# A change to a kernel

A Trainium2 kernel in Tile for eight cores. Each change is traced through the code before it is run; then its result is given, and at the end why.

## The reference

~~~python
import numpy as np
import jax
import jax.numpy as jnp
def _softmax(x, axis=-1):
    return jax.nn.softmax(x, axis=axis)
def _gelu(x):
    return jax.nn.gelu(x, approximate=True)
def _silu(x):
    return jax.nn.silu(x)
def _sigmoid(x):
    return jax.nn.sigmoid(x)
def _layernorm(x, axis=-1, eps=1e-05):
    m = jnp.mean(x, axis=axis, keepdims=True)
    v = jnp.var(x, axis=axis, keepdims=True)
    return (x - m) / jnp.sqrt(v + eps)
def _scatter_add(tgt, idx, src, axis=0):
    return tgt.at[idx].add(src)
def _segment_sum(src, seg, n):
    return jax.ops.segment_sum(src, seg, n)
kernel_name = 'mk_adj_resnorm_d2_adj_r2_f4ddbf'
def setup_float32(seed: int=0):
    np.random.seed(seed)
    _w = jnp.asarray
    def _rec_inputs():
        import jax
        import jax.numpy as jnp
        _gk = jax.random.key(0)
        x = -0.000125 + 0.9999 * jax.random.normal(jax.random.fold_in(_gk, 1), (128, 128, 128), jnp.float32)
        _a = jax.random.bernoulli(jax.random.fold_in(_gk, 2), 0.0625, (128, 128))
        _a = jnp.logical_or(_a, jnp.swapaxes(_a, -1, -2))
        _a = jnp.logical_or(_a, jnp.eye(128, dtype=bool))
        _af = _a.astype(jnp.float32)
        _af = _af * jax.random.uniform(jax.random.fold_in(_gk, 3), (128, 128), jnp.float32, 0.05, 0.000488281)
        adj = _af
        return (x, adj)
    x, adj = _rec_inputs()
    def _L0_gnn_setup():
        import jax, jax.numpy as jnp
        import numpy as np
        B, T, D, H = (64, 1024, 128, 128)
        MAX_SKIP = 4
        def _lstm_last(Wih, Whh, bih, bhh, xs):
            N, _, Hd = xs.shape
            bias = bih + bhh
            def step(carry, x_t):
                h, c = carry
                g = x_t @ Wih.T + h @ Whh.T + bias
                i, f, gg, o = jnp.split(g, 4, axis=-1)
                c = jax.nn.sigmoid(f) * c + jax.nn.sigmoid(i) * jnp.tanh(gg)
                h = jax.nn.sigmoid(o) * jnp.tanh(c)
                return ((h, c), None)
            init = (jnp.zeros((N, Hd), xs.dtype), jnp.zeros((N, Hd), xs.dtype))
            (h_last, _), _ = jax.lax.scan(step, init, jnp.swapaxes(xs, 0, 1))
            return h_last
        key = jax.random.key(0)
        ks = jax.random.split(key, 8)
        s = 0.05
        x = jax.random.normal(ks[0], (B, T, D), jnp.float32)
        adj = jax.random.uniform(ks[1], (T, T), jnp.float32) / T
        Wg0 = jax.random.normal(ks[2], (D, H), jnp.float32) * s
        bg0 = jnp.zeros((H,), jnp.float32)
        Wg1 = jax.random.normal(ks[3], (H, H), jnp.float32) * s
        bg1 = jnp.zeros((H,), jnp.float32)
        Wih = jax.random.normal(ks[4], (MAX_SKIP, 4 * H, H), jnp.float32) * s
        Whh = jax.random.normal(ks[5], (MAX_SKIP, 4 * H, H), jnp.float32) * s
        bih = jax.random.normal(ks[6], (MAX_SKIP, 4 * H), jnp.float32) * s
        bhh = jax.random.normal(ks[7], (MAX_SKIP, 4 * H), jnp.float32) * s
        return dict(x=x, adj=adj, Wg0=Wg0, bg0=bg0, Wg1=Wg1, bg1=bg1, Wih=Wih, Whh=Whh, bih=bih, bhh=bhh)
    _L0_gnn_all = _L0_gnn_setup()
    _L0_gnn_in = {k: v for k, v in _L0_gnn_all.items() if k in ('Wg0', 'bg0', 'Wg1', 'bg1', 'Wih', 'Whh', 'bih', 'bhh')}
    del _L0_gnn_all
    def _L1_gnn_setup():
        import jax, jax.numpy as jnp
        import numpy as np
        B, N, IN_DIM, OUT_DIM, H = (2, 2048, 128, 128, 4)
        HEAD_DIM = OUT_DIM // H
        EDGE_P = 0.01
        key = jax.random.key(0)
        k1, k2, k3 = jax.random.split(key, 3)
        h = jax.random.normal(k1, (B, N, IN_DIM), dtype=jnp.float32)
        W = jax.random.normal(k2, (IN_DIM, 3 * OUT_DIM), dtype=jnp.float32) / np.sqrt(IN_DIM)
        adj = (jax.random.uniform(k3, (N, N)) < EDGE_P).astype(jnp.float32)
        adj = jnp.maximum(adj, jnp.eye(N, dtype=jnp.float32))
        return {'h': h, 'W': W, 'adj': adj}
    _L1_gnn_all = _L1_gnn_setup()
    _L1_gnn_in = {k: v for k, v in _L1_gnn_all.items() if k in ('W',)}
    del _L1_gnn_all
    return {'x': x, 'adj': adj, 'L0_gnn_Wg0': _L0_gnn_in['Wg0'], 'L0_gnn_bg0': _L0_gnn_in['bg0'], 'L0_gnn_Wg1': _L0_gnn_in['Wg1'], 'L0_gnn_bg1': _L0_gnn_in['bg1'], 'L0_gnn_Wih': _L0_gnn_in['Wih'], 'L0_gnn_Whh': _L0_gnn_in['Whh'], 'L0_gnn_bih': _L0_gnn_in['bih'], 'L0_gnn_bhh': _L0_gnn_in['bhh'], 'L1_gnn_W': _L1_gnn_in['W']}
def reference_float32(x, adj, L0_gnn_Wg0, L0_gnn_bg0, L0_gnn_Wg1, L0_gnn_bg1, L0_gnn_Wih, L0_gnn_Whh, L0_gnn_bih, L0_gnn_bhh, L1_gnn_W):
    import jax
    import jax.numpy as jnp
    def _L0_gnn_ref(x, adj, Wg0, bg0, Wg1, bg1, Wih, Whh, bih, bhh):
        import jax, jax.numpy as jnp
        import numpy as np
        B, T, D, H = (64, 1024, 128, 128)
        MAX_SKIP = 4
        def _lstm_last(Wih, Whh, bih, bhh, xs):
            N, _, Hd = xs.shape
            bias = bih + bhh
            def step(carry, x_t):
                h, c = carry
                g = x_t @ Wih.T + h @ Whh.T + bias
                i, f, gg, o = jnp.split(g, 4, axis=-1)
                c = jax.nn.sigmoid(f) * c + jax.nn.sigmoid(i) * jnp.tanh(gg)
                h = jax.nn.sigmoid(o) * jnp.tanh(c)
                return ((h, c), None)
            init = (jnp.zeros((N, Hd), xs.dtype), jnp.zeros((N, Hd), xs.dtype))
            (h_last, _), _ = jax.lax.scan(step, init, jnp.swapaxes(xs, 0, 1))
            return h_last
        h = jax.nn.relu(jnp.einsum('ts,bsh->bth', adj, x @ Wg0 + bg0))
        h = jax.nn.relu(jnp.einsum('ts,bsh->bth', adj, h @ Wg1 + bg1))
        Bv, Tv, Hd = h.shape
        for p in range(1, MAX_SKIP + 1):
            nw = Tv // p
            wins = h[:, :nw * p, :].reshape(Bv * nw, p, Hd)
            last = _lstm_last(Wih[p - 1], Whh[p - 1], bih[p - 1], bhh[p - 1], wins)
            idx = jnp.arange(nw) * p + (p - 1)
            h = h.at[:, idx, :].set(last.reshape(Bv, nw, Hd))
        return h
    def _L1_gnn_ref(h, W, adj):
        import jax, jax.numpy as jnp
        import numpy as np
        B, N, IN_DIM, OUT_DIM, H = (2, 2048, 128, 128, 4)
        HEAD_DIM = OUT_DIM // H
        EDGE_P = 0.01
        Bn, Nn, _ = h.shape
        qkv = h @ W
        qkv = qkv.reshape(Bn, Nn, 3, H, HEAD_DIM).transpose(2, 0, 3, 1, 4)
        q, k, v = (qkv[0], qkv[1], qkv[2])
        mask = jnp.where(adj == 0, -jnp.inf, 0.0)
        scores = jnp.einsum('bhid,bhjd->bhij', q, k) / np.sqrt(HEAD_DIM) + mask
        attn = jax.nn.softmax(scores, axis=-1)
        out = jnp.einsum('bhij,bhjd->bhid', attn, v)
        return out.transpose(0, 2, 1, 3).reshape(Bn, Nn, OUT_DIM)
    x = _layernorm(x + _L0_gnn_ref(x, adj, L0_gnn_Wg0, L0_gnn_bg0, L0_gnn_Wg1, L0_gnn_bg1, L0_gnn_Wih, L0_gnn_Whh, L0_gnn_bih, L0_gnn_bhh), axis=-1)
    x = _layernorm(x + _L1_gnn_ref(x, L1_gnn_W, adj), axis=-1)
    return x
_drawn_inputs = setup_float32
def setup_float32(seed=0):
    import zlib
    import numpy as np
    out = dict(_drawn_inputs(seed))
    spreads = {'L0_gnn_bg0': (0.0, 0.8), 'L0_gnn_bg1': (0.0, 0.8)}
    factors = {'L0_gnn_Wg0': 8.0, 'L0_gnn_Wg1': 8.0, 'L0_gnn_Wih': 7.589, 'L0_gnn_Whh': 8.0}
    for name, (base, spread) in spreads.items():
        noise = np.random.default_rng([zlib.crc32(name.encode()), seed]).standard_normal(out[name].shape)
        drawn = base * np.exp(spread * noise) if base else spread * noise
        out[name] = jnp.asarray(drawn.astype(out[name].dtype))
    for name, factor in factors.items():
        out[name] = (out[name] * factor).astype(out[name].dtype)
    return out
def setup_inputs():
    return {k: jnp.asarray(v).astype(jnp.bfloat16) for k, v in setup_float32(0).items()}
def reference(**inputs):
    out = reference_float32(**{k: v.astype(jnp.float32) for k, v in inputs.items()})
    return jax.tree.map(lambda v: v.astype(jnp.bfloat16), out)
~~~

## The kernel

This version passes the check below. Parts that the changes do not touch are left out, as marked.

~~~python
from contextlib import ExitStack
import concourse.bass as bass
from concourse import mybir
from concourse.kernels.custom_comms.operand import get_peer_info
from concourse.libnrt import PhysicalAddress, logical_to_physical_core_id
from concourse.masks import make_identity
ACT = mybir.ActivationFunctionType
ALU = mybir.AluOpType
BF = mybir.dt.bfloat16
F32 = mybir.dt.float32
AX = mybir.AxisListType
# ... lines 12 to 39 stand in the diff
def c_act(n, sbuf=False, ptr=False):
    return 51 + 0.8333 * n + (42 if sbuf else 0) + (93 if ptr else 0)
def c_tt(n):
    return 69 + 0.52 * n
def c_dve(n):
    return 69 + 1.042 * n
def c_ts(n):
    return 69 + 0.26 * n
def c_pool_tt(n):
    return 145 + 1.9 * n
def c_pool_ts(n):
    return 160 + 0.8 * n
def c_pe(n):
    return PE_COL * max(64, n)
class Bank:
    def __init__(self, dt, size):
        self.dt, self.size = dt, size
        self.t = None
        self.first = None
        self.users = []
# ... lines 60 to 66 stand in the diff
        self.eng = None
class Plan:
    def __init__(self):
        self.ops = []
        self.writer = {}
# ... lines 72 to 80 stand in the diff
            self.readers.setdefault(k, []).append(o)
        for k in w:
            if k in self.writer:
                o.deps.add(self.writer[k])
# ... lines 85 to 96 left out
    def lat(self, a, b):
# ... lines 98 to 106 left out
    def order(self, nbanks, offset, tol):
        ops = self.ops
        inf = float("inf")
        for o in ops:
            o.ndeps, o.eng, o.est = len(o.deps), None, o.est0
            o.prio = offset.get(o.label, 0.0) - o.bl
            for b in o.banks:
                b.left = len(b.users)
        ready = [o for o in ops if o.ndeps == 0]
# ... lines 116 to 121 stand in the diff
            s2 = min(max(slots[i], slots[i + 1]) for i in range(0, nbanks, 2))
            for o in ready:
                t0 = o.est
                for b in o.banks:
                    if b.first is o:
# ... lines 127 to 133 stand in the diff
            pick = None
            for e, cands in best.items():
                m = min(c[0] for c in cands) + tol
                c = min((c for c in cands if c[0] <= m), key=lambda c: c[1:3])
                if pick is None or c[0] < pick[0]:
                    pick = c
# ... lines 140 to 145 stand in the diff
                        b.slot = min((i for i in range(nbanks) if slots[i] <= st + 0.01), key=lambda i: (slots[i ^ 1] < inf, -slots[i]))
                        slots[b.slot] = inf
                    else:
                        b.slot = max((i for i in range(0, nbanks, 2) if max(slots[i], slots[i + 1]) <= st + 0.01), key=lambda i: max(slots[i], slots[i + 1]))
# ... lines 150 to 162 left out
        return max(o.end for o in ops), sorted(ops, key=lambda o: (o.start, o.idx))
def core_of_rank(arm, r):
    return PhysicalAddress.from_phys(logical_to_physical_core_id(arm.logical - arm.logical % 8 + r, arm.node_id_4), node_id=arm.node_id_4)
def kernel(tc, ins, outs):
# ... lines 167 to 169 left out
    with ExitStack() as es:
        const = es.enter_context(tc.tile_pool(name="const", bufs=1))
        sb = es.enter_context(tc.tile_pool(name="sb", bufs=2))
        ps = es.enter_context(tc.tile_pool(name="ps", bufs=1, space=bass.MemoryType.PSUM))
        pl = Plan()
        ident = const.tile([128, 128], BF, name="ident")
# ... lines 176 to 199 left out
        b8 = const.tile([128, 4, 128], BF, name="b8")
# ... lines 201 to 208 left out
        wqkv = const.tile([128, 384], BF, name="wqkv")
# ... lines 210 to 214 left out
        xp = const.tile([128, 8, 2, 128], BF, name="xp")
# ... lines 216 to 218 left out
        wt = ps.tile([128, 256], F32, name="w", offset=6 * 2048)
        for _ in range(WARM):
# ... lines 221 to 228 stand in the diff
        for _ in range(2):
            nc.tensor.matmul(wt[:], idle[:, 0:128], idle[:], start=True, stop=True)
        nc.vector.tensor_copy(out=adjT[:], in_=pt0[:])
        selc = const.tile([128, 8], F32, name="selc")
        nc.vector.tensor_reduce(out=selc[:], in_=ident[:, :].rearrange("p (h c) -> p c h", h=4)[:, 0:8, :], axis=AX.X, op=ALU.max)
        sel = const.tile([128, 4, 128], BF, name="sel")
        nc.gpsimd.tensor_copy(out=sel[:], in_=selc[:, 0:4].unsqueeze(2).broadcast_to([128, 4, 128]))
# ... lines 236 to 252 stand in the diff
        def bc(ap, n):
            return ap.unsqueeze(1).broadcast_to([128, n, ap.shape[1]])
        evs = [const.tile([128, 8, 2 * 128], BF, name=f"ev{i}") for i in range(8)]
        def bank(dt=F32, size=1):
            return Bank(dt, size)
        def T(b):
            if b.t is None:
                b.t = ps.tile([128, 512 * b.size], b.dt, name="w", offset=b.slot * 2048)
            return b.t
        def eng_copy(e, out_, in_, mul=None):
            if e == "ACT":
                if mul is None:
                    nc.scalar.copy(out=out_, in_=in_)
                else:
                    nc.scalar.mul(out=out_, in_=in_, mul=mul)
            else:
                v = nc.vector if e == "DVE" else nc.gpsimd
                if mul is None:
                    v.tensor_copy(out=out_, in_=in_)
                else:
                    v.tensor_scalar(out=out_, in0=in_, scalar1=mul, scalar2=None, op0=ALU.mult)
        def mm(o, l, r, start, stop):
            nc.tensor.matmul(o, l, r, start=start, stop=stop, skip_group_check=True)
        def EV(n):
            return {"DVE": c_dve(n), "ACT": c_act(n)}
        def EVT(n):
            return {"DVE": c_tt(n), "ACT": c_act(n)}
        wT = {}
        def prep_w(p, nm):
            src = whh[:, p - 1] if nm == "hh" else (wih0[:, 0] if p == 0 else wih[:, p - 1])
# ... lines 283 to 285 left out
            def f1(e):
                for j in range(4):
                    nc.tensor.transpose(T(b)[:, j * 128:(j + 1) * 128], src[:, j, :], ident[:])
            def f2(e):
# ... lines 290 to 296 stand in the diff
            pl.op({"DVE": c_dve(512)} if p >= 1 else EV(512), f2, r=[b], w=[(nm, p)], banks=[b])
        def prep_b():
            b = bank()
# ... lines 300 to 306 stand in the diff
            kcol = const.tile([128, 4], F32, name="kcol")
            ext = const.tile([128, 1, 4, 128], BF, name="ext")
            nc.vector.tensor_tensor(kcol[:], ident[:, 0:4], ident[:, 4:8], op=ALU.add)
# ... lines 310 to 312 left out
        def prep_mask():
            adjpp = const.tile([128, 128], BF, name="adjpp")
            b = bank(BF)
            pl.op({"POOL": c_pool_ts(128)}, lambda e: nc.gpsimd.tensor_copy(out=adjpp[:].rearrange("p (two s) -> p two s", two=2), in_=adjp[:].rearrange("p (s two) -> p two s", two=2)),
                  r=["adjp"], w=["adjpp"])
            pl.op({"PE": c_pe(128)}, lambda e: nc.tensor.transpose(T(b)[:, 0:128], adjpp[:], ident[:]), r=["adjpp"], w=[b], banks=[b])
            def msk(o, i):
                nc.vector.tensor_scalar(out=o[:], in0=i, scalar1=0.0, scalar2=NEG, op0=ALU.is_equal, op1=ALU.mult)
# ... lines 321 to 326 stand in the diff
            W = NB * 128
            b1, b2, b3, b4 = (bank() for i in range(4))
            yT = sb.tile([128, W], BF, name=f"l0a{g}", tag=f"l0a{NB}", bufs=2)
            h1 = sb.tile([128, W], BF, name=f"l0b{g}", tag=f"l0b{NB}", bufs=2)
            zT = sb.tile([128, W], BF, name=f"l0c{g}", tag=f"l0c{NB}", bufs=2)
            hT = const.tile([128, NB, 128], BF, name=f"hT{g}")
            hTs[g] = hT
            def f1(e):
                for b in range(NB):
                    mm(T(b1)[:, b * 128:(b + 1) * 128], xg[:, b, :], adjT[:], b == 0, True)
            def f2(e):
# ... lines 338 to 340 left out
            def f3(e):
# ... lines 342 to 359 left out
        def lstm(g, p):
            hT = hTs[g]
            nw = 128 // p
# ... lines 363 to 369 stand in the diff
                if "t" not in d:
                    d["t"] = sb.tile([128, w], BF, name=f"{tag}{g}", tag=f"{tag}{g}", bufs=bufs)
                return d["t"]
            for s in range(p):
                last = s == p - 1
                gates = [k for k in GO if k != 1 or s > 0]
                xin = hT[:, :, s:nw * p:p]
                K = ("lg", g, p, s)
                lo = 1 - (s > 0)
                Lnx, tht, prt, hpt = ({} for _ in range(4))
                def L(a, b, d=Lcur):
                    return mk(d, "L", 640 * NB, 3)[:, a * N:b * N]
                def L5(d=Lcur):
                    return mk(d, "L", 640 * NB, 3)[:, 0:5 * N].rearrange("q (a n) -> q a n", a=5)
                def cd(d=Lnx):
                    return mk(d, "L", 640 * NB, 3)[:, 0:N]
                def th(d=tht):
                    return mk(d, "th", 128 * NB, 2)[:, 0:N]
                def pr(d=prt):
                    return mk(d, "pr", 128 * NB, 2)[:, 0:2 * N]
                def hp(d=hpt):
                    return mk(d, "hp", 64 * NB, 2)[:, 0:N]
# ... lines 392 to 400 stand in the diff
                def R(k, where=where):
                    b, c = where[k]
                    return T(b)[:, c:c + N]
                for b, d in regs:
# ... lines 405 to 417 stand in the diff
                              r=[("hT", g), ("ih", q)] + (["b8"] if merged else []) + ([("lg", g, p, s - 1, "gates")] if s else []), w=[b], banks=[b])
                    if s > 0:
                        def fh(e, ks=ks, R=R, hprev=hprev):
# ... lines 421 to 464 stand in the diff
                            nc.vector.scalar_tensor_tensor(cd(), pr()[:, 0:N], 0.5, pr()[:, N:2 * N], op0=ALU.mult, op1=ALU.add)
                        else:
                            nc.vector.tensor_tensor(cd(), pr()[:, 0:N], pr()[:, N:2 * N], op=ALU.add)
# ... lines 468 to 486 stand in the diff
            sk = [(key, "st", i) for i in range(n // 2)]
# ... lines 488 to 494 stand in the diff
                    m, r, c = st[:, b // 2, b % 2, 1:2], rs[:, b // 2, b % 2:b % 2 + 1], nb[:, b // 2, b % 2:b % 2 + 1]
                    if e == "ACT":
                        nc.scalar.activation(dst[:, b, :], u[:, b, :], ACT.Identity, scale=r, bias=c)
                    else:
                        v = nc.vector if e == "DVE" else nc.gpsimd
                        v.tensor_scalar(out=dst[:, b, :], in0=u[:, b, :], scalar1=m, scalar2=r, op0=ALU.subtract, op1=ALU.mult)
# ... lines 501 to 557 stand in the diff
                        r = slice(32 * h, 32 * h + 32)
# ... lines 559 to 578 stand in the diff
                    for j in range(2):
                        for h in range(4):
                            r = slice(32 * h, 32 * h + 32)
                            i = h % 2
                            o = T(S2[h // 2])[:, i * 512 + b * 128:i * 512 + (b + 1) * 128]
                            if j == 0:
# ... lines 585 to 603 stand in the diff
                        for h in range(4):
                            o = (par * 4 + h) * 33
                            for b2 in range(2):
                                b = pr * 2 + b2
                                c = b * 128 + par * 64
# ... lines 609 to 615 stand in the diff
                def fu(e, u2=u2, ao=ao, pr=pr):
# ... lines 617 to 625 stand in the diff
                        rank = arm.logical % 8
                        to = get_peer_info(arm.pa, core_of_rank(arm, 0))
                        cc.remote_dma(ev[:, rank, :], ob[:].rearrange("q b d -> q (b d)"), remote_sem=cc.sems[i],
                                      pid=to.peer_pid, routing_id=to.peer_routing_id, dma_engine_mask=to.peer_dma_mask)
                        if rank == 0:
                            inc = sum(get_peer_info(core_of_rank(arm, r), arm.pa).peer_dma_mask.bit_count() for r in range(8))
                            cc.wait_inc(cc.sems[i], inc, acquire=[ev[:]])
                            nc.sync.dma_start(out=ov[i], in_=ev[:])
# ... lines 634 to 636 left out
        pl.label = "l0 0"
        l0(0)
        pl.label = "prep"
# ... lines 640 to 648 left out
        pl.label = "mask"
        prep_mask()
        for g in range(NG):
# ... lines 652 to 663 stand in the diff
            with tc.manual_schedule():
                for o in seq:
                    o.fn(o.eng)
~~~

## The check

Each version is built for the chip and then run in the instruction-level simulator with its race detector on. The run must end, and the outputs must be finite and agree with the reference within bounds. A version can fail by a data race, a semaphore race, a deadlock, NaN or inf, wrong values, a read of memory that it has not written, or a refusal by the build. The simulator fills memory that was never written with NaN and refuses most reads of bytes that still belong to an earlier tile. Tile gives a tile its slot at its first write; tiles of one tag take their slots in the order in which the code first writes them, while other ready work may be reordered; a deadlock over slots is found when the kernel is built. The race detector takes semaphore waits and drains, with what follows from them, as order. Queue order serves between TensorE's matmuls and transposes, except in the row-tile case below; on another engine it does not order a compute instruction's write after an earlier compute instruction's read, whatever the distance. It also counts as data races, when nothing orders them, two engines on one PSUM bank and 32-partition quadrant, reads included; two matmuls from different row tiles of one tiling mode into one bank and quadrant; and two Pool instructions in which different Q7 cores both read or both write the same 16 partitions, the cores being counted from each operand's start partition. A wait on an engine's compute instruction covers its earlier compute instructions. Most reads of SBUF or PSUM bytes last written under another tensor's name are refused, padding included.

## Change 1, to the kernel above

~~~diff
--- before.py
+++ after.py
@@ -12,28 +12,31 @@
 NBS = (4, 4, 4, 4)
 NG = len(NBS)
 B0 = [sum(NBS[:g]) for g in range(NG)]
+TANH = ((3, 4),)
+UNITS = ((0, 0, 4), (1, 0, 4), (2, 0, 4), (3, 0, 4))
 NEG = -1.0e30
 EPS = 1e-5
 GROUPS = [list(range(8))]
-GO = (1, 0, 2, 3)
-POS = {1: 0, 0: 1, 2: 2, 3: 3}
+GO = (1, 0, 3, 2)
+POS = {1: 1, 0: 2, 3: 3, 2: 4}
 PE_COL = 0.515
 LAT = 150.0
 LAT_SAME = 128.0
 HOP = {('PE', 'ACT'): 197.0, ('PE', 'DVE'): 196.0, ('ACT', 'PE'): 163.0, ('DVE', 'PE'): 150.0, ('ACT', 'POOL'): 180.0, ('POOL', 'DVE'): 70.0,
        ('POOL', 'POOL'): 98.0, ('PE', 'PE'): 0.0, ('DVE', 'ACT'): 128.0, ('ACT', 'DVE'): 148.0, ('DVE', 'POOL'): 155.0, ('ACT', 'ACT'): 150.0, ('DVE', 'DVE'): 127.0, ('POOL', 'ACT'): 120.0}
 WARM = 12
+TABLE = 1283.0
 START = 2500.0
 LOADS = {("x", 0): 4100.0, "wg0": 4300.0, "bg0": 5000.0, "wg1": 4500.0, "bg1": 5200.0, ("w", "ih", 0): 4800.0, "b8": 5950.0, ("x", 1): 5950.0,
          ("w", "ih", 1): 7150.0, ("w", "ih", 2): 7150.0, ("w", "ih", 3): 7150.0, ("w", "hh", 1): 8350.0, ("w", "hh", 2): 8350.0,
          ("w", "hh", 3): 8350.0, ("x", 2): 9100.0, ("x", 3): 9800.0, "wqkv": 10100.0, "adjp": 10300.0, "xp": 11800.0}
-TOL = 41.8
+TOL = 0.0
 OFFSET = {
-    "attn 0": 503, "attn 1": 10603, "attn 2": 15874, "attn 3": 36297, "l0 0": -29284, "l0 1": -21156, "l0 2": -14571, "l0 3": 2442,
-    "lstm 0 1": -58920, "lstm 0 2": -6021, "lstm 0 3": 8114, "lstm 0 4": -28355, "lstm 1 1": 11690, "lstm 1 2": 3210, "lstm 1 3": -99056,
-    "lstm 1 4": -16371, "lstm 2 1": -59218, "lstm 2 2": 243736, "lstm 2 3": -7213, "lstm 2 4": 5269, "lstm 3 1": 21537, "lstm 3 2": 54392,
-    "lstm 3 3": -122743, "lstm 3 4": 9695, "mask": 101445, "norm 0": 243, "norm 1": -45132, "norm 2": -106980, "norm 3": 16154, "out 0": -41958,
-    "out 1": 28665, "out 2": -15664, "out 3": -43360, "prep": 6134, "prep 1": -171124, "prep 2": 4858, "prep 3": 1038,
+    "attn 0 0": -583969, "attn 1 1": -97325, "attn 2 2": -38096, "attn 3 3": -58355, "l0 0": -284952, "l0 1": -100085, "l0 2": -141070, "l0 3": 27645,
+    "lstm 0 1": -523096, "lstm 0 2": 135, "lstm 0 3": 16239, "lstm 0 4": -134506, "lstm 1 1": -152843, "lstm 1 2": 21141, "lstm 1 3": -246693,
+    "lstm 1 4": -131042, "lstm 2 1": -453528, "lstm 2 2": 435519, "lstm 2 3": 75845, "lstm 2 4": 59638, "lstm 3 1": -4599, "lstm 3 2": 25670,
+    "lstm 3 3": -428249, "lstm 3 4": -10096, "mask": 472693, "norm 0 0": -16700, "norm 1 1": 129278, "norm 2 2": -54970, "norm 3 3": -256116,
+    "out 0 0": 149656, "out 1 1": -12617, "out 2 2": 16215, "out 3 3": 214523, "prep": -2958, "prep 1": -389579, "prep 2": 206452, "prep 3": -129278,
 }
 def input_shard_spec():
     return {"x": (("core_a", "core_b", "hbm"), None, None)}
@@ -60,7 +63,7 @@
         self.slot = None
         self.left = 0
 class Op:
-    __slots__ = ("engs", "fn", "deps", "succ", "prio", "label", "bl", "banks", "ndeps", "est", "est0", "eng", "start", "end", "idx", "lat")
+    __slots__ = ("engs", "fn", "deps", "succ", "prio", "label", "bl", "banks", "ndeps", "est", "est0", "eng", "start", "end", "idx", "lat", "table")
     def __init__(self, engs, fn, label, est0):
         self.engs, self.fn, self.label, self.est0 = engs, fn, label, est0
         self.deps, self.succ, self.banks = set(), [], []
@@ -72,9 +75,9 @@
         self.readers = {}
         self.label = None
         self.arrive = {}
-    def op(self, engs, fn, r=(), w=(), banks=(), lat=None):
+    def op(self, engs, fn, r=(), w=(), banks=(), lat=None, table=0):
         o = Op(engs, fn, self.label, max([self.arrive.get(k, 0.0) for k in r], default=0.0))
-        o.idx, o.lat = len(self.ops), lat
+        o.idx, o.lat, o.table = len(self.ops), lat, table
         for k in r:
             if k in self.writer:
                 o.deps.add(self.writer[k])
@@ -116,6 +119,7 @@
         free = {"PE": START, "ACT": START, "DVE": START, "POOL": START, "DMA": 0.0}
         slots = [0.0] * nbanks
         done = 0
+        table = 1
         while ready:
             best = {}
             s1 = min(slots)
@@ -127,7 +131,8 @@
                         t0 = max(t0, s1 if b.size == 1 else s2)
                 if t0 == inf:
                     continue
-                fin, e, d = min((max(t0, free[e]) + d, e, d) for e, d in o.engs.items())
+                fin, e, d = min((max(t0, free[e]) + d + (TABLE if o.table not in (0, table) else 0.0), e, d) for e, d in o.engs.items())
+                d += TABLE if o.table not in (0, table) else 0.0
                 best.setdefault(e, []).append((fin - d, o.prio, o.idx, e, d, o))
             if not best:
                 return inf, None
@@ -140,6 +145,7 @@
             st, _, _, e, d, o = pick
             o.eng, o.start, o.end = e, st, st + d
             free[e] = o.end
+            table = o.table or table
             for b in o.banks:
                 if b.first is o:
                     if b.size == 1:
@@ -221,8 +227,8 @@
             nc.tensor.matmul(wt[:], idle[:, 0:128], idle[:], start=True, stop=True)
         ones = const.tile([128, 1], BF, name="ones")
         nc.vector.memset(ones[:], 1.0)
-        half = const.tile([128, 1], BF, name="half")
-        nc.vector.memset(half[:], 0.5)
+        first = const.tile([128, 1], BF, name="first")
+        nc.scalar.activation(first[:], ones[:], ACT.Sigmoid)
         adjT = const.tile([128, 128], BF, name="adjT")
         pt0 = ps.tile([128, 128], BF, name="w", offset=7 * 2048)
         nc.tensor.transpose(pt0[:], adj[:], ident[:])
@@ -236,17 +242,17 @@
         ind = const.tile([128, 4], BF, name="ind")
         for c, k in enumerate(GO):
             nc.vector.tensor_tensor(ind[:, c:c + 1], ident[:, k:k + 1], ident[:, k + 4:k + 5], op=ALU.add)
-        nc.vector.tensor_tensor(ind[:, 2:3], ind[:, 2:3], ind[:, 2:3], op=ALU.add)
-        gsc = const.tile([128, 512], BF, name="gsc")
+        nc.vector.tensor_tensor(ind[:, 3:4], ind[:, 3:4], ind[:, 3:4], op=ALU.add)
+        gsc = const.tile([128, 128], BF, name="gsc")
         nc.vector.memset(gsc[:], 1.0)
-        nc.vector.memset(gsc[:, 256:384], 2.0)
+        nc.vector.memset(gsc[:, 64:96], 2.0)
         nhalf = const.tile([128, 4], F32, name="nhalf")
         nc.gpsimd.memset(nhalf[:], -0.5)
         mask = const.tile([128, 128], BF, name="mask")
         maskT = const.tile([128, 128], BF, name="maskT")
-        mxs = [const.tile([128, 128], BF, name=f"mx{i}") for i in range(NG)]
-        vas = [const.tile([128, NBS[i] * 4, 33], BF, name=f"va{i}") for i in range(NG)]
-        for i in range(NG):
+        mxs = [const.tile([128, 128], BF, name=f"mx{i}") for i in range(len(UNITS))]
+        vas = [const.tile([128, UNITS[i][2] * 4, 33], BF, name=f"va{i}") for i in range(len(UNITS))]
+        for i in range(len(UNITS)):
             nc.gpsimd.memset(mxs[i][:], 0.0)
             nc.gpsimd.memset(vas[i][:, :, 32:33], 1.0)
         bcol = const.tile([128, 4], F32, name="bcol")
@@ -290,7 +296,7 @@
                 src_ = T(b)[:, 0:512].rearrange("i (j q) -> i q j", j=4)
                 dst = t[:].rearrange("i (q j) -> i q j", j=4)
                 if p >= 1:
-                    nc.vector.tensor_tensor(dst, src_, gsc[:].rearrange("i (q j) -> i q j", j=4), op=ALU.mult)
+                    nc.vector.tensor_tensor(dst, src_, gsc[:].unsqueeze(2).broadcast_to([128, 128, 4]), op=ALU.mult)
                 else:
                     eng_copy(e, dst, src_)
             pl.op({"PE": 4 * c_pe(128)}, f1, r=[("w", nm, p)], w=[b], banks=[b])
@@ -300,7 +306,7 @@
             def f1(e):
                 for p in range(1):
                     for k in range(4):
-                        mm(T(b)[:, p * 4 + k:p * 4 + k + 1], ext[:, p, k, :], (ones if k == 2 else half)[:], p == 0 and k == 0, True)
+                        mm(T(b)[:, p * 4 + k:p * 4 + k + 1], ext[:, p, k, :], ones[:], p == 0 and k == 0, True)
             def f0(e):
                 for k in range(4):
                     nc.gpsimd.tensor_scalar(out=ext[:, :, k, :], in0=b8[:, 0:1, :], scalar1=kcol[:, k:k + 1], scalar2=None, op0=ALU.mult)
@@ -321,6 +327,10 @@
             pl.op({"DVE": 110}, lambda e: msk(mask, adjpp[:]), r=["adjpp"], w=["mask"])
             pl.op({"DVE": c_dve(128)}, lambda e: msk(maskT, T(b)[:, 0:128]), r=[b], w=["maskT"], banks=[b])
         hTs, ys = {}, {}
+        sforms = []
+        def sform():
+            sforms.append(("sigmoid", len(sforms)))
+            return sforms[-1]
         def l0(g):
             xg = xs[g]
             NB = NBS[g]
@@ -363,7 +373,7 @@
             NB = NBS[g]
             N = NB * nw
             q = p - 1
-            merged, stt = p >= 2, p >= 3
+            merged, stt = p >= 2, (g, p) in TANH
             TA = ACT.Tanh
             Lcur, hprev = {}, None
             def mk(d, tag, w, bufs):
@@ -392,9 +402,9 @@
                 if p == 1:
                     regs = [(bank(), {k: 0}) for k in gates]
                 elif p == 2:
-                    regs = [(bank(size=2), {0: 1, 2: 512 / N, 3: 512 / N + 1})] if s == 0 else [(bank(size=2), {1: 0, 0: 1, 2: 512 / N, 3: 512 / N + 1})]
+                    regs = [(bank(size=2), {k: POS[k] - 1 for k in gates})]
                 elif p == 3 and s > 0:
-                    regs = [(bank(size=2), {1: 0, 0: 1, 2: 512 / N, 3: 512 / N + 1})]
+                    regs = [(bank(size=2), {1: 0, 0: 1, 3: 2, 2: 512 / N})]
                 else:
                     regs = [(bank(), {k: i for i, k in enumerate(gates)})]
                 where = {k: (b, int(i * N + .5)) for b, d in regs for k, i in d.items()}
@@ -405,13 +415,9 @@
                     ks = list(d)
                     def fx(e, ks=ks, R=R, xin=xin, s=s, b=b):
                         if merged:
-                            if b.size == 2:
-                                for i in range(2):
-                                    a = 1 if i == 0 and s == 0 else 0
-                                    mm(T(b)[:, 512 * i + a * N:512 * i + 2 * N], b8[:, q, :], ind[:, 2 * i + a:2 * i + 2].unsqueeze(2).broadcast_to([128, 2 - a, N]), True, False)
-                            else:
-                                n = len(ks)
-                                mm(T(b)[:, 0:n * N], b8[:, q, :], ind[:, 4 - n:4].unsqueeze(2).broadcast_to([128, n, N]), True, False)
+                            runs = [(0, 0, 3), (512, 3, 4)] if p == 3 and s else ([(512 * i + (i == 0 and s == 0) * N, 2 * i + (i == 0 and s == 0), 2 * i + 2) for i in range(2)] if p == 2 else [(0, 4 - len(ks), 4)])
+                            for c, i, j in runs:
+                                mm(T(b)[:, c:c + (j - i) * N], b8[:, q, :], ind[:, i:j].unsqueeze(2).broadcast_to([128, j - i, N]), True, False)
                         for i, k in enumerate(ks):
                             mm(R(k), wT["ih", q][:, k * 128:(k + 1) * 128], xin, i == 0 and not merged, s == 0)
                     o = pl.op({"PE": len(ks) * (2 if merged else 1) * c_pe(N)}, fx,
@@ -421,44 +427,46 @@
                             for k in ks:
                                 mm(R(k), wT["hh", q][:, k * 128:(k + 1) * 128], hprev["t"][:, 0:N], False, True)
                         pl.op({"PE": len(ks) * c_pe(N)}, fh, r=[("h", g, p, s - 1), ("hh", q)], w=[b], banks=[b])
+                SG = ACT.Sigmoid
                 if merged:
                     b = regs[0][0]
                     n = len(gates)
-                    def fa(e, b=b, n=n, L=L):
-                        if b.size == 2 and n == 3:
-                            nc.scalar.activation(L(2, 5), T(b)[:, N:4 * N], TA, scale=0.5)
-                        elif b.size == 2:
-                            src = T(b)[:].rearrange("q (a n) -> q a n", a=2)[:, :, 0:2 * N]
-                            nc.scalar.activation(L(1, 5).rearrange("q (a n) -> q a n", a=2), src, TA, scale=0.5)
-                        else:
-                            nc.scalar.activation(L(5 - n, 5), T(b)[:, 0:n * N], TA, scale=0.5)
-                    pl.op({"ACT": c_act(n * N)}, fa, r=[b], w=[(K, "gates"), (K, "fi"), (K, "g"), (K, "o")], banks=[b])
-                else:
-                    for k in gates:
+                    g0 = where[gates[0]][1]
+                    def fa(e, b=b, n=n, g0=g0, L=L, a=5 - n, z=5):
+                        z = min(z, a + n)
+                        nc.scalar.activation(L(a, z), T(b)[:, g0:g0 + (z - a) * N], TA if stt else SG, scale=0.5 if stt else 1.0)
+                    def fg(e, L=L, R=R):
+                        nc.scalar.activation(L(4, 5), R(2), TA, scale=0.5)
+                    if stt and where[2][1] == g0 + (n - 1) * N:
+                        pl.op({"ACT": c_act(n * N)}, fa, r=[b], w=[(K, "gates"), (K, "fi"), (K, "g"), (K, "o")], banks=[b])
+                    else:
+                        pl.op({"ACT": c_act((n - 1) * N)}, lambda e, fa=fa: fa(e, z=4), r=[b], w=[(K, "fi"), (K, "o")] + ([] if stt else [sform()]), banks=[b], table=0 if stt else 1)
+                        pl.op({"ACT": c_act(N)}, fg, r=[b], w=[(K, "g"), (K, "gates")], banks=[b])
+                else:
+                    for k in (0, 2, 3):
                         def fa(e, k=k, L=L, R=R):
-                            c = POS[k] + 1
-                            nc.scalar.activation(L(c, c + 1), R(k), TA, scale=1.0 if k == 2 else 0.5, bias=bcol[:, q * 4 + k:q * 4 + k + 1])
-                        key = {0: "fi", 1: "f", 2: "g", 3: "o"}[k]
-                        pl.op({"ACT": c_act(N, ptr=True)}, fa, r=[where[k][0], "bcol"], w=[(K, key)] + ([(K, "gates")] if k == 3 else []), banks=[where[k][0]])
-                def fs(e, a, b, L=L):
-                    v = nc.vector if e == "DVE" else nc.gpsimd
-                    v.tensor_scalar(out=L(a, b), in0=L(a, b), scalar1=0.5, scalar2=0.5, op0=ALU.mult, op1=ALU.add)
-                pl.op({"DVE": c_ts(N), "POOL": c_pool_ts(N)}, lambda e, fs=fs: fs(e, 4, 5), r=[(K, "o")], w=[(K, "so")])
-                if not stt:
-                    a = 1 if s > 0 else 2
-                    pl.op({"DVE": c_ts((3 - a) * N)}, lambda e, a=a, fs=fs: fs(e, a, 3), r=[(K, "fi"), (K, "f")], w=[(K, "sfi")])
+                            nc.scalar.activation(L(POS[k], POS[k] + 1), R(k), TA if k == 2 else SG, bias=bcol[:, q * 4 + k:q * 4 + k + 1])
+                        key = {0: "fi", 2: "g", 3: "o"}[k]
+                        pl.op({"ACT": c_act(N, ptr=True)}, fa, r=[where[k][0], "bcol"], w=[(K, key)] + ([(K, "gates")] if k == 3 else []) + ([] if k == 2 else [sform()]),
+                              banks=[where[k][0]], table=0 if k == 2 else 1)
+                if stt:
+                    def fs(e, L=L):
+                        v = nc.vector if e == "DVE" else nc.gpsimd
+                        v.tensor_scalar(out=L(3, 4), in0=L(3, 4), scalar1=0.5, scalar2=0.5, op0=ALU.mult, op1=ALU.add)
+                    pl.op({"DVE": c_ts(N), "POOL": c_pool_ts(N)}, fs, r=[(K, "o")], w=[(K, "so")])
+                    def gate(o, t, v):
+                        nc.vector.scalar_tensor_tensor(o, t, 1.0, v, op0=ALU.add, op1=ALU.mult)
+                    ok, cost = (K, "so"), c_dve
+                else:
                     def gate(o, t, v):
                         nc.vector.tensor_tensor(o, t, v, op=ALU.mult)
-                    fik, cost = (K, "sfi"), c_tt
-                else:
-                    def gate(o, t, v):
-                        nc.vector.scalar_tensor_tensor(o, t, 1.0, v, op0=ALU.add, op1=ALU.mult)
-                    fik, cost = (K, "fi"), c_dve
+                    ok, cost = (K, "o"), c_tt
+                fik = (K, "fi")
                 if s == 0:
-                    pl.op({"DVE": cost(N)}, lambda e, cd=cd, L=L, gate=gate: gate(cd(), L(2, 3), L(3, 4)),
+                    pl.op({"DVE": cost(N)}, lambda e, cd=cd, L=L, gate=gate: gate(cd(), L(2, 3), L(4, 5)),
                           r=[fik, (K, "g")], w=[("c", g, p, s)])
                 else:
-                    pl.op({"DVE": cost(2 * N)}, lambda e, pr=pr, L5=L5, gate=gate: gate(pr().rearrange("q (a n) -> q a n", a=2), L5()[:, 1:3, :], L5()[:, 0:4:3, :]),
+                    pl.op({"DVE": cost(2 * N)}, lambda e, pr=pr, L5=L5, gate=gate: gate(pr().rearrange("q (a n) -> q a n", a=2), L5()[:, 1:3, :], L5()[:, 0:5:4, :]),
                           r=[fik, (K, "g"), ("c", g, p, s - 1)], w=[(K, "pr")])
                     def fc(e, pr=pr, cd=cd):
                         if stt:
@@ -468,19 +476,20 @@
                     pl.op({"DVE": cost(N)}, fc, r=[(K, "pr")], w=[("c", g, p, s)])
                 pl.op({"ACT": c_act(N, sbuf=True)}, lambda e, th=th, cd=cd: nc.scalar.activation(th(), cd(), TA, scale=0.5 if stt else 1.0), r=[("c", g, p, s)], w=[(K, "th")])
                 if not last:
-                    pl.op({"DVE": c_tt(N)}, lambda e, hp=hp, L=L, th=th: nc.vector.tensor_tensor(hp(), L(4, 5), th(), op=ALU.mult),
-                          r=[(K, "so"), (K, "th")], w=[("h", g, p, s)])
+                    pl.op({"DVE": c_tt(N)}, lambda e, hp=hp, L=L, th=th: nc.vector.tensor_tensor(hp(), L(3, 4), th(), op=ALU.mult),
+                          r=[ok, (K, "th")], w=[("h", g, p, s)])
                     hprev = hpt
                     Lcur = Lnx
                 else:
                     def fw(e, L=L, th=th):
-                        nc.vector.tensor_tensor(hT[:, :, p - 1:nw * p:p], L(4, 5).rearrange("q (b w) -> q b w", b=NB),
+                        nc.vector.tensor_tensor(hT[:, :, p - 1:nw * p:p], L(3, 4).rearrange("q (b w) -> q b w", b=NB),
                                                 th().rearrange("q (b w) -> q b w", b=NB), op=ALU.mult)
-                    pl.op({"DVE": c_tt(N) if p == 1 else c_dve(N)}, fw, r=[(K, "so"), (K, "th")], w=[("hT", g)])
+                    pl.op({"DVE": c_tt(N) if p == 1 else c_dve(N)}, fw, r=[ok, (K, "th")], w=[("hT", g)])
         def lnorm(key, u, n, ukey, dst, dkey):
-            st = sb.tile([128, n // 2, 2, 3], F32, name="st", tag=f"st{n}", bufs=4)
-            ve = sb.tile([128, n // 2, 2], F32, name="ve", tag=f"ve{n}", bufs=4)
-            rs = sb.tile([128, n // 2, 2], F32, name="rs", tag=f"rs{n}", bufs=4)
+            sfx = "_".join(str(c) for c in key)
+            st = const.tile([128, n // 2, 2, 3], F32, name=f"st{sfx}")
+            ve = const.tile([128, n // 2, 2], F32, name=f"ve{sfx}")
+            rs = const.tile([128, n // 2, 2], F32, name=f"rs{sfx}")
             for i in range(n // 2):
                 pl.op({"DVE": c_dve(256)}, lambda e, i=i: nc.vector.bn_stats(out=st[:, i].rearrange("q a c -> q (a c)"), in_=u[:, 2 * i:2 * i + 2, :].rearrange("q r d -> q d r")),
                       r=[ukey], w=[(key, "st", i)])
@@ -488,7 +497,7 @@
             pl.op({"POOL": 155}, lambda e: nc.gpsimd.tensor_scalar(out=ve[:], in0=st[:, :, :, 2], scalar1=1.0 / 128, scalar2=EPS, op0=ALU.mult, op1=ALU.add),
                   r=sk, w=[(key, "ve")])
             pl.op({"POOL": 345 + 160 * n}, lambda e: nc.gpsimd.tensor_tensor(rs[:].rearrange("q a r -> q (a r)"), ve[:].rearrange("q a r -> q (a r)"), nhalf[:, 0:n], op=ALU.pow), r=[(key, "ve")], w=[(key, "rs")])
-            nb = sb.tile([128, n // 2, 2], F32, name="nb", tag=f"nb{n}", bufs=4)
+            nb = const.tile([128, n // 2, 2], F32, name=f"nb{sfx}")
             pl.op({"DVE": 75}, lambda e: nc.vector.scalar_tensor_tensor(nb[:], st[:, :, :, 1], -1.0, rs[:], op0=ALU.mult, op1=ALU.mult), r=sk + [(key, "rs")], w=[(key, "nb")])
             for b in range(n):
                 def fa(e, b=b):
@@ -501,57 +510,57 @@
                 on_act = b >= n // 2
                 pl.op({"ACT": 387, "DVE": 223} if on_act else {"DVE": 223, "POOL": 763}, fa, r=[ukey, (key, "rs"), sk[b // 2]] + ([(key, "nb")] if on_act else []), w=[(dkey, b)])
         qks = {}
-        def l1a(g):
-            hT = hTs[g]
-            NB = NBS[g]
+        def l1a(k):
+            g, b0, NB = UNITS[k]
+            hT = hTs[g][:, b0:b0 + NB, :]
             W = NB * 128
-            P0 = B0[g] // 2
+            P0 = (B0[g] + b0) // 2
             b1, b2, bqk, bv = bank(BF), bank(BF), bank(size=2), bank()
-            u = sb.tile([128, NB, 128], BF, name=f"u{g}", tag=f"u{NB}", bufs=2)
-            y = const.tile([128, NB, 128], BF, name=f"y{g}")
-            ys[g] = y
-            yT = sb.tile([128, W], BF, name=f"yT{g}", tag=f"yT{NB}", bufs=2)
-            qk = const.tile([128, 2 * W], BF, name=f"qk{g}")
-            va = vas[g]
+            u = const.tile([128, NB, 128], BF, name=f"u{k}")
+            y = const.tile([128, NB, 128], BF, name=f"y{k}")
+            ys[k] = y
+            yT = const.tile([128, W], BF, name=f"yT{k}")
+            qk = const.tile([128, 2 * W], BF, name=f"qk{k}")
+            va = vas[k]
             def f1(e):
                 for i in range(NB):
                     nc.tensor.transpose(T(b1)[:, i * 128:(i + 1) * 128], hT[:, 2 * (i // 2):2 * (i // 2) + 2, i % 2:128:2], ident[:])
             pl.op({"PE": NB * c_pe(128)}, f1, r=[("hT", g)], w=[b1], banks=[b1])
             pl.op({"DVE": c_tt(W)}, lambda e: nc.vector.tensor_tensor(u[:].rearrange("q b d -> q (b d)"), T(b1)[:, 0:W], xp[:, P0:P0 + NB // 2].rearrange("q a c d -> q (a c d)"), op=ALU.add),
-                  r=[b1, "xp"], w=[("u", g)], banks=[b1])
-            lnorm(("ln1", g), u, NB, ("u", g), y, ("y", g))
+                  r=[b1, "xp"], w=[("u", k)], banks=[b1])
+            lnorm(("ln1", k), u, NB, ("u", k), y, ("y", k))
             def f2(e):
                 o = T(b2)[:, 0:W].rearrange("q (pr b two s) -> q pr b two s", pr=NB // 2, b=2, two=2)
                 for i in range(NB):
                     nc.tensor.transpose(o[:, i // 2, :, i % 2, :], y[:, i, :], ident[:])
-            pl.op({"PE": NB * c_pe(128)}, f2, r=[(("y", g), b) for b in range(NB)], w=[b2], banks=[b2])
-            pl.op(EVT(W), lambda e: eng_copy(e, yT[:], T(b2)[:, 0:W]), r=[b2], w=[("yT", g)], banks=[b2])
+            pl.op({"PE": NB * c_pe(128)}, f2, r=[(("y", k), b) for b in range(NB)], w=[b2], banks=[b2])
+            pl.op(EVT(W), lambda e: eng_copy(e, yT[:], T(b2)[:, 0:W]), r=[b2], w=[("yT", k)], banks=[b2])
             def fqk(e):
                 for i in range(2):
                     mm(T(bqk)[:, i * 512:i * 512 + W], wqkv[:, i * 128:(i + 1) * 128], yT[:], True, True)
-            pl.op({"PE": 2 * c_pe(W)}, fqk, r=[("yT", g), "wqkv"], w=[bqk], banks=[bqk])
-            pl.op(EV(2 * W), lambda e: eng_copy(e, qk[:].rearrange("q (a n) -> q a n", a=2), T(bqk)[:].rearrange("q (a n) -> q a n", a=2)[:, :, 0:W]), r=[bqk], w=[("qk", g)], banks=[bqk])
+            pl.op({"PE": 2 * c_pe(W)}, fqk, r=[("yT", k), "wqkv"], w=[bqk], banks=[bqk])
+            pl.op(EV(2 * W), lambda e: eng_copy(e, qk[:].rearrange("q (a n) -> q a n", a=2), T(bqk)[:].rearrange("q (a n) -> q a n", a=2)[:, :, 0:W]), r=[bqk], w=[("qk", k)], banks=[bqk])
             def f3(e):
                 for b in range(NB):
                     mm(T(bv)[:, b * 128:(b + 1) * 128], yT[:, b * 128:(b + 1) * 128], wqkv[:, 256:384], b == 0, True)
-            pl.op({"PE": NB * c_pe(128)}, f3, r=[("yT", g)], w=[bv], banks=[bv])
-            pl.op(EV(W), lambda e: eng_copy(e, va[:, :, 0:32], T(bv)[:, 0:W].rearrange("q (a c) -> q a c", c=32)), r=[bv], w=[("v", g)], banks=[bv])
-            qks[g] = (qk[:, 0:W], qk[:, W:2 * W], va)
+            pl.op({"PE": NB * c_pe(128)}, f3, r=[("yT", k)], w=[bv], banks=[bv])
+            pl.op(EV(W), lambda e: eng_copy(e, va[:, :, 0:32], T(bv)[:, 0:W].rearrange("q (a c) -> q a c", c=32)), r=[bv], w=[("v", k)], banks=[bv])
+            qks[k] = (qk[:, 0:W], qk[:, W:2 * W], va)
         ats = {}
-        def l1b(g):
-            qT, kT, va = qks[g]
-            mx = mxs[g]
-            NB = NBS[g]
+        def l1b(k):
+            qT, kT, va = qks[k]
+            mx = mxs[k]
+            NB = UNITS[k][2]
             W = NB * 128
-            nm = sb.tile([128, 128], BF, name=f"nm{g}", tag="nm", bufs=2)
-            at = sb.tile([128, 4, W], BF, name=f"at{g}", tag=f"at{NB}", bufs=2)
-            ats[g] = at
+            nm = const.tile([128, 128], BF, name=f"nm{k}")
+            at = const.tile([128, 4, W], BF, name=f"at{k}")
+            ats[k] = at
             S = [bank(size=2) for _ in range(2)]
             for hp in range(2):
                 def fm(e, S=S[hp]):
                     for i in range(2):
                         mm(T(S)[:, i * 512:i * 512 + W], ident[:], bc(mask[:], NB), True, False)
-                pl.op({"PE": 2 * c_pe(W)}, fm, r=[("qk", g), "mask"], w=[S[hp]], banks=[S[hp]])
+                pl.op({"PE": 2 * c_pe(W)}, fm, r=[("qk", k), "mask"], w=[S[hp]], banks=[S[hp]])
             def fs(e):
                 for b in range(NB):
                     for h in range(4):
@@ -559,20 +568,20 @@
                         c = slice(b * 128, (b + 1) * 128)
                         i = h % 2
                         mm(T(S[h // 2])[:, i * 512 + b * 128:i * 512 + (b + 1) * 128], qT[r, c], kT[r, c], False, True)
-            pl.op({"PE": NB * c_pe(128) + 100}, fs, r=[("qk", g)], w=S, banks=S)
+            pl.op({"PE": NB * c_pe(128) + 100}, fs, r=[("qk", k)], w=S, banks=S)
             for hp in range(2):
                 pl.op({"DVE": c_dve(2 * W)}, lambda e, S=S[hp], hp=hp: nc.vector.tensor_reduce(
                     out=mx[:].rearrange("q (h c) -> q h c", c=32)[:, 2 * hp:2 * hp + 2, 0:NB], in_=T(S)[:].rearrange("q (h n) -> q h n", h=2)[:, :, 0:W].rearrange("q h (b j) -> q h b j", b=NB), axis=AX.X, op=ALU.max),
-                    r=[S[hp]], w=[("mx", g, hp)], banks=[S[hp]])
+                    r=[S[hp]], w=[("mx", k, hp)], banks=[S[hp]])
             bm = bank(BF)
-            pl.op({"PE": c_pe(128)}, lambda e: nc.tensor.transpose(T(bm)[:, 0:128], mx[:], ident[:]), r=[("mx", g, h) for h in range(2)], w=[bm], banks=[bm])
-            pl.op({"DVE": c_tt(128), "ACT": c_act(128)}, lambda e: eng_copy(e, nm[:], T(bm)[:, 0:128], -1.0), r=[bm], w=[("nm", g)], banks=[bm])
+            pl.op({"PE": c_pe(128)}, lambda e: nc.tensor.transpose(T(bm)[:, 0:128], mx[:], ident[:]), r=[("mx", k, h) for h in range(2)], w=[bm], banks=[bm])
+            pl.op({"DVE": c_tt(128), "ACT": c_act(128)}, lambda e: eng_copy(e, nm[:], T(bm)[:, 0:128], -1.0), r=[bm], w=[("nm", k)], banks=[bm])
             S2 = [bank(size=2) for _ in range(2)]
             for hp in range(2):
                 def fm2(e, S=S2[hp]):
                     for i in range(2):
                         mm(T(S)[:, i * 512:i * 512 + W], ident[:], bc(maskT[:], NB), True, False)
-                pl.op({"PE": 2 * c_pe(W)}, fm2, r=[("mx", g, hp), "maskT"], w=[S2[hp]], banks=[S2[hp]])
+                pl.op({"PE": 2 * c_pe(W)}, fm2, r=[("mx", k, hp), "maskT"], w=[S2[hp]], banks=[S2[hp]])
             def ft(e):
                 for b in range(NB):
                     c = slice(b * 128, (b + 1) * 128)
@@ -585,19 +594,19 @@
                                 mm(o, kT[r, c], qT[r, c], False, False)
                             else:
                                 mm(o, sel[r, b, :], nm[r, :], False, True)
-            pl.op({"PE": 2 * NB * c_pe(128) + 100}, ft, r=[("nm", g), ("qk", g)], w=S2, banks=S2)
+            pl.op({"PE": 2 * NB * c_pe(128) + 100}, ft, r=[("nm", k), ("qk", k)], w=S2, banks=S2)
             for hp in range(2):
                 pl.op({"ACT": c_act(2 * W)}, lambda e, S=S2[hp], hp=hp: nc.scalar.activation(at[:, hp * 2:hp * 2 + 2, :], T(S)[:].rearrange("q (h n) -> q h n", h=2)[:, :, 0:W], ACT.Exp, scale=32.0 ** -0.5),
-                      r=[S2[hp]], w=[("at", g, hp)], banks=[S2[hp]])
-        def l1c(g):
-            at, y = ats[g], ys[g]
-            va = qks[g][2]
-            for pr in range(NBS[g] // 2):
-                key = ("ln2", g, pr)
-                ao = sb.tile([128, 8, 32], BF, name=f"ao{g}{pr}", tag="ao", bufs=2)
-                u2 = sb.tile([128, 2, 128], BF, name=f"u2{g}{pr}", tag="u2", bufs=3)
-                ob = sb.tile([128, 2, 128], BF, name=f"ob{g}{pr}", tag="ob", bufs=4)
-                rc = sb.tile([128, 8, 1], F32, name=f"rc{g}{pr}", tag="rc", bufs=3)
+                      r=[S2[hp]] + sforms, w=[("at", k, hp)], banks=[S2[hp]], table=2)
+        def l1c(k):
+            at, y = ats[k], ys[k]
+            va = qks[k][2]
+            for pr in range(UNITS[k][2] // 2):
+                key = ("ln2", k, pr)
+                ao = const.tile([128, 8, 32], BF, name=f"ao{k}{pr}")
+                u2 = const.tile([128, 2, 128], BF, name=f"u2{k}{pr}")
+                ob = const.tile([128, 2, 128], BF, name=f"ob{k}{pr}")
+                rc = const.tile([128, 8, 1], F32, name=f"rc{k}{pr}")
                 po = bank()
                 def f1(e, po=po, pr=pr):
                     for par in range(2):
@@ -609,7 +618,7 @@
                                 mm(T(po)[64 * b2:64 * b2 + 64, o:o + 33], at[:, h, c:c + 64], va[:, b * 4 + h, :], par == 0 and h == 0, True)
                 def pov(po=po):
                     return T(po)[:, 0:264].rearrange("q (a c) -> q a c", c=33)
-                pl.op({"PE": 16 * 25}, f1, r=[("at", g, 0), ("at", g, 1), ("v", g)], w=[po], banks=[po])
+                pl.op({"PE": 16 * 25}, f1, r=[("at", k, 0), ("at", k, 1), ("v", k)], w=[po], banks=[po])
                 pl.op({"DVE": c_dve(8) + 30}, lambda e, pov=pov, rc=rc: nc.vector.reciprocal(rc[:], pov()[:, :, 32:33]), r=[po], w=[(key, "rc")], banks=[po])
                 pl.op({"DVE": c_dve(256)}, lambda e, pov=pov, rc=rc, ao=ao: nc.vector.tensor_tensor(ao[:], pov()[:, :, 0:32], rc[:].broadcast_to([128, 8, 32]), op=ALU.mult),
                       r=[po, (key, "rc")], w=[(key, "ao")], banks=[po])
@@ -617,9 +626,9 @@
                     v = nc.vector if e == "DVE" else nc.gpsimd
                     v.tensor_tensor(u2[:].rearrange("q b d -> q (b d)"), ao[:].rearrange("q a c -> q (a c)"),
                                     y[:, pr * 2:pr * 2 + 2, :].rearrange("q b d -> q (b d)"), op=ALU.add)
-                pl.op({"DVE": c_tt(256), "POOL": c_pool_tt(256)}, fu, r=[(key, "ao"), (("y", g), pr * 2), (("y", g), pr * 2 + 1)], w=[(key, "u2")])
+                pl.op({"DVE": c_tt(256), "POOL": c_pool_tt(256)}, fu, r=[(key, "ao"), (("y", k), pr * 2), (("y", k), pr * 2 + 1)], w=[(key, "u2")])
                 lnorm(key, u2, 2, (key, "u2"), ob, (key, "ob"))
-                def fsend(e, ob=ob, i=B0[g] // 2 + pr):
+                def fsend(e, ob=ob, i=(B0[UNITS[k][0]] + UNITS[k][1]) // 2 + pr):
                     ev = evs[i]
                     ov = out[:, :, :].rearrange("(r pr b) (s two) d -> pr (b s) r (two d)", r=8, b=2, two=2)
                     for arm in tc.SwitchCoreId([mybir.EngineType.Pool, mybir.EngineType.SP], n=128):
@@ -652,12 +661,15 @@
             for p in range(1, 5):
                 pl.label = f"lstm {g} {p}"
                 lstm(g, p)
-            pl.label = f"norm {g}"
-            l1a(g)
-            pl.label = f"attn {g}"
-            l1b(g)
-            pl.label = f"out {g}"
-            l1c(g)
+        for g in range(NG):
+            for k, un in enumerate(UNITS):
+                if un[0] == g:
+                    pl.label = f"norm {g} {k}"
+                    l1a(k)
+                    pl.label = f"attn {g} {k}"
+                    l1b(k)
+                    pl.label = f"out {g} {k}"
+                    l1c(k)
         pl.levels()
         _, seq = pl.order(8, OFFSET, TOL)
         with tc.collective(replica_groups=GROUPS, shared_outs=[e[:] for e in evs], sems=8) as cc:
~~~

### Trace

1. The hunks, in the diff's order.
- Constants: `TANH`, `UNITS`, a new `GO` and `POS`, `TABLE`, `TOL`, and new `OFFSET` labels.
- `Op.table`, `Plan.op(table=)` and `order`: cost of an activation table switch.
- `half` becomes `first` (a Sigmoid ACTIVATE); `ind` doubles column 3; `gsc` shrinks to 128 columns; `mxs` and `vas` are sized by `UNITS`.
- `prep_w` broadcasts `gsc`; `prep_b` uses `ones` for every gate.
- `lstm`: gate order, `regs`, bias runs, sigmoid or tanh forms, and L blocks.
- `lnorm`, `l1a`, `l1b`, `l1c`: tiles move from rotating `sb` tags to `const`; keys go by unit k; the exp op reads `sforms`.
- Main loop: all `lstm` calls are planned before any `l1a`.

2. L layout. `POS = {1: 1, 0: 2, 3: 3, 2: 4}` gives blocks c 0, f 1, i 2, o 3, g 4. The product takes `L5()[:, 1:3, :]` (f, i) and `L5()[:, 0:5:4, :]` (blocks 0 and 4, so c and g), giving f·c and i·g. At s = 0, `gate(cd(), L(2, 3), L(4, 5))` is i·g. The output uses `L(3, 4)`, which is o. The tile holds 640·4 = 2560 columns = 5·512, so p = 1 (N = 512) fits. The layout agrees everywhere.

3. PSUM places and bias runs with NB = 4.
- p = 2, N = 256: `POS[k] - 1` puts f at 0, i at 256, o at 512, g at 768. At s = 0 the runs are (256, 1, 2) and (512, 2, 4); at s = 1 they are (0, 0, 2) and (512, 2, 4).
- p = 3, N = 168, s = 0: i 0, o 168, g 336, ending at 504; the run is (0, 1, 4). For s = 1, 2: f 0, i 168, o 336, ending at 504, and g at 512; the runs are (0, 0, 3) and (512, 3, 4).
- p = 4, N = 128: runs (0, 1, 4), then (0, 0, 4), ending at 512.

No matmul crosses a bank. `ind` columns are f, i, o, g in `GO` order and column 3 (g) is doubled, so each run gets its own gate's bias. Does each bank get exactly one `start=True`? Yes: each run is alone in its bank, and the weight matmuls pass False when merged. By the Trainium skill's PSUM page a first matmul clears the bits of its whole bank on the 32-partition quadrants it writes, and later ones add where bits are set; every gate column was set by its run.

4. Scales. The old `gsc` had 2.0 at flat columns 256 to 383, which are q = 64 to 95 for all j. The new `gsc[:, 64:96]` broadcast over j covers the same elements, so g is doubled for prep indices 1 to 3. `fg` applies tanh with `scale=0.5`, which gives tanh(g); `fa` applies Sigmoid with scale 1.0 to undoubled gates. For p = 1 weights are undoubled, all biases come from `ones`, and both functions use scale 1. The printed use of `half` is replaced by `ones`; no printed line still names it.

5. The reads of `fa`. With `z=4`, p = 2, s = 0: n = 3, a = 2, g0 = 256, so columns 256 to 767 (i, o) go to L(2, 4). At s = 1: 0 to 767 to L(1, 4). For p = 3, s = 1: 0 to 503. The read over two banks is of one tile that the same ops wrote. For (3, 4), `where[2][1] == g0 + (n - 1) * N` holds at every s, so one tanh covers all gates. That form carries 2c: (i+1)·g = 2ig, then 0.5·(f+1)·2c + (i+1)·g, with tanh at 0.5 and o restored by `fs` on L(3, 4). The values are right.

6. Planned order for new keys. Is any read emitted before its writer? The product reads (K, "fi"), (K, "g") and the previous c. The output reads (K, "o") or (K, "so"). `fa` writes "fi" and "o" together, and p = 1 writes "o" at k = 3. Defaults bind `L`, `R`, `fa`, `n` and `g0` per step, so no lambda sees a later step. Closed by `r=[ok, (K, "th")]` and `r=[fik, (K, "g"), ...]`.

7. Tile slots. L has 3 buffers per group; step s uses one and its cd opens the next. The next p starts with `r=[("hT", g), ...]` after `fw`, so older tiles have had their accesses emitted. The l0 tags keep 2 buffers for 4 groups: group 2 arrives at 9100 against 4100 for group 0, and group 3 at 9800 against 5950. Changed priorities could stretch this, but each tile's life in the `l0` chains is short beside the gaps. The moved tiles leave rotation altogether, so their slot waits vanish.

8. Can `order` run out of banks? Every exp reads all `sforms`, so a unit holds two double banks for S2 until the last sigmoid. Two units together would hold all eight, and if an LSTM still needed one, `return inf, None` would leave `seq` None. `OFFSET` has a tuned entry for every new label, and `order` is deterministic in Python, so an offset search would have rejected an infinite result. The greedy run is too long to do by hand; this stays a risk.

9. SBUF bytes per partition.
- L 61440, th 8192, pr 8192, hp 4096, l0 6144: 88064.
- `evs` 32768, `hT` 4096: 124928.
- u, y, yT 12288; qk 8192; at 16384; nm 1024: 162816.
- ao, u2, ob 12288; rc 256; va 4224; mx 1024: 180608.
- mask, maskT, adjpp, adjT, ident 1280; sel 1024; gsc 256; ext 1024; b8 1024; wqkv 768; xp 4096: 190080.
- Seven `wT` at 1024, if the left-out line makes them [128, 512]: 197248.
- Columns and `lnorm` tiles, padded to 32: about 1888, so 199136.

Inputs in left-out lines come on top: x 4096, raw weights 7168, and about 2048 for wg, bg, adj, adjp and idle. The estimate is 212448 against about 208 KiB (the Trainium skill's SBUF page says about 208 KiB usable). It fits by a few hundred bytes, but part rests on unprinted lines, so it is a real but unproved risk.

10. Names and indices. `sfx` gives `stln1_0`, `stln2_0_1` and so on, all distinct. The `hTs[g][:, b0:b0 + NB, :]` view is whole with b0 = 0. P0 = 0, 2, 4, 6, and the send index runs 0 to 7 once each. `first` is written from `ones` after its memset and read by nobody.

11. Legality. `gsc` with an inner step of 0 is an SBUF input beside one PSUM input on VectorE, which is allowed. Sigmoid and tanh share a table set by the Trainium skill's ScalarE page, and loads are placed by the compiler. The table cost in `order` is consistent: `fin` includes TABLE, then `d` does, so `fin - d` is the start.

12. Weighing. No race, wrong value or unwritten read follows from the printed lines. The riskiest new access is the three-gate ACTIVATE over two banks, closed by `g0 + (z - a) * N` matching the run columns. What remains is tight space first, then bank exhaustion in `order`, neither shown to happen. The forecast is a pass.

Verdict before the run: it passes the check (chance of passing: 73 in 100).

### Result

The version passed the check.

## Why change 1 passed

A near version gave wrong values:

~~~text
AssertionError: relative error 1.050632e-01 > 2e-2
assert 0.10506324049532484 < 0.02
~~~

From that version to this one:

~~~diff
--- before.py
+++ after.py
@@ -244,7 +244,7 @@
             nc.vector.tensor_tensor(ind[:, c:c + 1], ident[:, k:k + 1], ident[:, k + 4:k + 5], op=ALU.add)
         nc.vector.tensor_tensor(ind[:, 3:4], ind[:, 3:4], ind[:, 3:4], op=ALU.add)
-        gsc = const.tile([128, 4], BF, name="gsc")
+        gsc = const.tile([128, 128], BF, name="gsc")
         nc.vector.memset(gsc[:], 1.0)
-        nc.vector.memset(gsc[:, 2:3], 2.0)
+        nc.vector.memset(gsc[:, 64:96], 2.0)
         nhalf = const.tile([128, 4], F32, name="nhalf")
         nc.gpsimd.memset(nhalf[:], -0.5)
@@ -297,5 +297,5 @@
                 dst = t[:].rearrange("i (q j) -> i q j", j=4)
                 if p >= 1:
-                    nc.vector.tensor_tensor(dst, src_, bc(gsc[:], 128), op=ALU.mult)
+                    nc.vector.tensor_tensor(dst, src_, gsc[:].unsqueeze(2).broadcast_to([128, 128, 4]), op=ALU.mult)
                 else:
                     eng_copy(e, dst, src_)
~~~

The near version breaks at the doubling of the g gate's weights for p of 2 and more. `fg` runs tanh with `scale=0.5`, and so does the single tanh of the `TANH` form. The weights behind g must therefore be doubled, and those of f, i and o must not. `prep_w` writes `t[:].rearrange("i (q j) -> i q j", j=4)`, so flat column = 4q + j, and gate k is read as columns `k * 128:(k + 1) * 128`. Gate 2 is columns 256 to 383, which is q = 64 to 95 with every j. `nc.vector.memset(gsc[:, 64:96], 2.0)`, broadcast over j, marks exactly these, as the old 512-column `gsc` did.

The near version held four factors and set `gsc[:, 2:3]`, broadcast over q. That doubles j = 2, every column 4q + 2: 32 of g's 128 columns, and also 32 each of f, i and o. The other 96 g columns reach tanh at half their weight contribution, while the bias in `ind` column 3 is doubled for all of g. All is finite, initialised and ordered, so only the comparison sees it: `relative error 1.050632e-01 > 2e-2`. The two versions differ in those lines alone. The deciding rule is the code's own column layout.

On a chip. No chip run of this version is shown, and a pass in the simulator leaves that open.

The trace in hindsight. The forecast was right. Step 4 decided it: it matched "q = 64 to 95 for all j" to the old columns 256 to 383, the very mapping the near version broke. Step 12 named the three-gate ACTIVATE as the riskiest access instead; the near run fails in `gsc`.

The sums of step 9 recount to 212448 and a margin of a few hundred bytes.

Step 9 rested partly on left-out tiles, step 8 on a supposed offset search, and step 7 on l0 chains being "short". The pass settles these doubts: SBUF space sufficed, `order` found a schedule with eight banks, and no slot deadlock arose.

To carry over. When a per-column factor table is shrunk and broadcast through a rearranged view, write the flat index (here 4q + j) and check which axis, q or j, selects the gate. Compare the marked columns with the old table and with the slices that later read each gate.
